# A change to a kernel

A Trainium2 kernel in raw Bass. Each change is traced through the code before it is run; then its result is given, and at the end why.

## The inputs

The reference program's inputs, by name, type and shape:

~~~text
x: float32 [1, 4096, 512]
ctx_1024: float32 [1, 3202, 512]
itok_BxS2_4_31999: int32 [1, 3202]
ctxb_2048x64: float32 [1, 3202, 64]
L0_xattn_A: float32 [64, 64]
L0_xattn_Bmat: float32 [512, 64]
L0_xattn_Cmat: float32 [64, 512]
L0_xattn_W_in: float32 [512, 512]
L0_xattn_b_in: float32 [512]
L0_xattn_W_qkv: float32 [1536, 512]
L0_xattn_b_qkv: float32 [1536]
L0_xattn_W_o: float32 [512, 512]
L0_xattn_b_o: float32 [512]
L0_xattn_W_prog: float32 [512, 64]
L0_xattn_b_prog: float32 [512]
L0_xattn_g1: float32 [512]
L0_xattn_beta1: float32 [512]
L0_xattn_g2: float32 [512]
L0_xattn_beta2: float32 [512]
~~~

## The kernel

This version passes the check below. Parts that the changes do not touch are left out, as marked.

~~~python
from contextlib import ExitStack
import concourse.bass as bass
from concourse import mybir
F32 = mybir.dt.float32
F32R = mybir.dt.float32r
I32 = mybir.dt.int32
ALU = mybir.AluOpType
ACT = mybir.ActivationFunctionType
AX_X = mybir.AxisListType.X
P = 128
T = 4096
KEYS = 3202
NT = -(-KEYS // P)
KPAD = NT * P
H = 512
FC = H // P
NH = 8
HD = H // NH
SD = 64
EPS = 1e-5
SCALE = HD ** -0.5
GT = 2
GW = GT * P
X_G = T // GW
# ... lines 25 to 28 left out
LN_SLOTS = 4
# ... lines 30 to 33 left out
UNITS = BLOCKS * PAIRS
NJ = NT // 2
# ... lines 36 to 40 left out
M_FIRST = NM + 2 * M_LEAD
def maxima_of(u, j):
    if u == 0:
        first, last = M_FIRST * j // NJ, M_FIRST * (j + 1) // NJ
    else:
        first = M_FIRST + 2 * (NJ * (u - 1) + j)
        last = first + 2
    return [(i // NM + 1, i % NM) for i in range(first, min(last, NM * (UNITS - 1)))]
# ... lines 49 to 54 left out
P_TILES = [t for t in range(NT) if t not in A_TILES + B_TILES]
# ... lines 56 to 61 left out
LCH = 16
NCH = T // LCH
WARM = 12
SCAN_FROM = LCH - WARM
SCAN_TO = 2 * LCH - 1
TOL2 = 2.0 ** -38
MOD_LO = 96
def wait(eng, sem, value):
    if value > 0:
        eng.wait_ge(sem, value)
def projected(n):
    return 4 * (n + 1) if n < X_G else 4 * X_G + 6 * (n + 1 - X_G)
def x_slot(n):
    return n % X_SLOTS if n < NG - 1 else (NG - 1 - 4) % X_SLOTS
def x_before(n):
    return n - X_SLOTS if n < NG - 1 else n - 4
def x_turn(n):
    return sum(x_slot(m) == x_slot(n) for m in range(n + 1))
def unit(w):
# ... lines 81 to 86 stand in the diff
    return 16 * ((len(A_TILES) + 1) * (u // 2) + A_TILES.index(t) + 1)
def b_sum(u, t):
    return 16 * (len(B_TILES) * u + B_TILES.index(t) + 1)
def build(nc, x, ctx, ctxb, w_qkv_t, w_o_t, w_in, bmat, w_prog_t, a_t, cmat, cols, bo_rows, b_prog, out):
    es = ExitStack()
    with es:
        base = -(-nc.sbuf_base // 32) * 32
        es.enter_context(nc.sbuf_tensor("arena", [P, 53200], F32))
        def at(name, shape, offset, dt=F32):
            return nc.alloc_sbuf_tensor_at(name, shape, dt, offset=base + 4 * offset)
        def sem(name):
            return es.enter_context(nc.semaphore(name))
# ... lines 99 to 102 left out
        o_scratch = nc.dram_tensor("o_scratch", [BLOCKS, 2, PAIRS, P, QB], F32).ap()
        VV = PAIRS * 2 * KPAD
        RR = VV + NT * H
        kk = at("kk", [P, PAIRS, 2, KPAD], 0, F32R)
        v = at("v", [P, NT, H], VV)
# ... lines 108 to 110 left out
        x_slots = [at("xs0", [P, GT, H], RR + 10240)] \
# ... lines 112 to 114 left out
        wkv = at("wkv", [P, 2, 2, FC, H], RR, F32R)
        n0 = at("n0", [P, 2, FC, GW], RR + 8192, F32R)
# ... lines 117 to 120 left out
        def q_stage(slot, lo):
            return kk[:, 1 + slot, lo, 0:FC * GW].rearrange("p (c k) -> p c k", c=FC)
        def n_part(slot, lo):
            return kk[:, :, lo, TAIL:KPAD] if slot else n0[:, lo]
        qh = [at("qh0", [P, QB], RR + 11264, F32R)] + [at(f"qh{i}", [P, QB], RR + QB * (i - 1), F32R) for i in (1, 2)]
        ql = [at(f"ql{i}", [P, QB], RR + 1024 + QB * i, F32R) for i in (0, 1)]
        sh = [at(f"sh{i}", [P, QB], RR + 2048 + QB * i, F32R) for i in (0, 1)]
        pt = [at(f"pt{i}", [P, 2 * QB], RR + 3072 + 2 * QB * i) for i in range(4)] \
            + [at(f"pt{i}", [P, 2 * QB], 2 * QB * (i - 4)) for i in (4, 5)]
        accp = [at(f"accp{i}", [P, 2 * QB], RR + 7168 + 2 * QB * i) for i in (0, 1)]
# ... lines 131 to 136 left out
        acca = [at("acca0", [P, 2 * QB], RR + 9216), at("acca1", [P, 2 * QB], 3072)]
        ost = at("ost", [P, 2, QB], RR + 10240, F32R)
        mxp = at("mxp", [P, QT, HD + 1], RR + 11776)
        mx_part = at("mx_part", [P, QT, 2, 7], RR + 12040)
        oraw = at("oraw", [P, QB], RR + 12096)
        lnb = at("lnb", [P, 64], RR + 12096)
        stats1 = lnb[:, 0:24].rearrange("p (t s) -> p t s", t=2 * GT)
        mv1 = lnb[:, 24:32].rearrange("p (t s) -> p t s", t=2 * GT)
        ve1 = lnb[:, 32:36]
        yi1 = lnb[:, 36:40].bitcast(I32)
        yb1 = lnb[:, 40:44]
        ya1 = lnb[:, 44:52].rearrange("p (s t) -> p s t", s=2)
        nmr1 = lnb[:, 52:60].rearrange("p (s t) -> p s t", s=2)
        ones_row = at("ones_row", [P, P], RR + 12608, F32R)
        ident = at("ident", [P, P], RR + 12736)
        ones = at("ones", [P, HD], RR + 12864)
# ... lines 153 to 165 stand in the diff
        wo_raw = at("wo_raw", [P, FC, H], 10752)
        wo_hl = at("wo_hl", [P, 2, FC, H], 12800, F32R)
        og = at("og", [P, OG_SLOTS, 2, FC, GW], 6656, F32R)
        xb = at("xb", [P, 2, GT, H], 16896)
        bo = at("bo", [P, H], 18944)
        bvb = at("bvb", [P, FC, P], 19456)
        x1_first = at("x1_first", [P, 10 * GT, H], 19968)
        x1_last = at("x1_last", [P, 6 * GT, H], 0)
        su = at("su", [P, T], 30208)
        su_seq = at("su_seq", [P, T], 10752)
        nt = at("nt", [P, 2, FC, GW], 34320)
# ... lines 177 to 179 left out
        def x1(d):
            return x1_first[:, GT * d:GT * (d + 1)] if d < 10 else x1_last[:, GT * (d - 10):GT * (d - 9)]
        u_high = at("u_high", [P, T], RR)
        c1 = at("c1", [P, H], RR + 8192, F32R)
        c2 = at("c2", [P, H], RR + 8704, F32R)
        s1 = at("s1", [P, 2, GW], RR + 9216, F32R)
        s2 = at("s2", [P, 2, GW], RR + 9728, F32R)
        cb_sb = at("cb_sb", [P, NT, SD], RR + 4608)
        wp_sb = at("wp_sb", [SD, H], RR + 6272)
        bp = at("bp", [1, H], RR + 6784)
        cb_sum = at("cb_sum", [P, SD], RR + 7296)
# ... lines 191 to 196 stand in the diff
        end1 = work[SD:2 * SD, 0:NCH]
        diff = work[SD:2 * SD, NCH:2 * NCH]
        ends = work[0:SD, 512:512 + NCH]
        bound = work[0:SD, 768:768 + NCH]
        excess = xn[0:SD, 0, 0, 0:NCH]
        u_tokens = u_low.rearrange("p (k c) -> p c k", c=NCH)
        uv_steps = su[:, :].rearrange("p (k c) -> p k c", c=NCH)
        v_steps = v_all.rearrange("p (k c) -> p k c", c=NCH)
        v_seq = su_seq[SD:2 * SD, :]
        u_steps = u_high[SD:2 * SD, :].rearrange("p (c k) -> p k c", k=LCH)
        s_steps = s_all[0:SD, :].rearrange("p (c k) -> p k c", k=LCH)
        g1, be1, g2, be2, bq, bk, bv_, bin_ = (col[:, i, :] for i in range(8))
        ps = es.enter_context(nc.psum_tensor("ps", [P, 8, 512], F32))
        cols_loaded = sem("cols_loaded"); w_loaded = [sem("wq_loaded"), sem("wk_loaded"), sem("wv_loaded")]
        win_loaded = sem("win_loaded")
        consts = sem("consts"); ones_set = sem("ones_set")
        bias_mm = sem("bias_mm"); bias_ready = sem("bias_ready")
        wu_mm = sem("wu_mm"); wu_raw = sem("wu_raw"); cu_mm = sem("cu_mm"); wu_ready = sem("wu_ready")
        wq_hi = sem("wq_hi"); wq_lo = sem("wq_lo"); w_scaled = sem("w_scaled"); wkv_hi = sem("wkv_hi"); wkv_lo = sem("wkv_lo")
        xs_loaded = [sem(f"xs_loaded_{i}") for i in range(X_SLOTS)]
        ln_step = sem("ln_step"); ln_ready = sem("ln_ready"); normed = sem("normed"); turned = sem("turned")
        n_hi = sem("n_hi"); n_ready = sem("n_ready"); proj_done = sem("proj_done")
        q_hi = sem("q_hi"); q_ready = sem("q_ready"); q_stored = [sem("q_stored_0"), sem("q_stored_1")]
        k_stored = sem("k_stored"); k_loaded = sem("k_loaded")
        v_ready = sem("v_ready"); k_hi = sem("k_hi"); k_ready = sem("k_ready")
        qh_loaded = [sem(f"qh_loaded_{i}") for i in range(3)]; ql_loaded = [sem(f"ql_loaded_{i}") for i in range(2)]
        max_done = sem("max_done"); max_taken = sem("max_taken"); max_ready = sem("max_ready")
        max_turned = sem("max_turned"); shift_ready = sem("shift_ready")
        scored = sem("scored"); sh_stored = sem("sh_stored"); shb_loaded = sem("shb_loaded")
        shifted = sem("shifted"); exped = sem("exped"); pv_done = sem("pv_done")
        added_a = [sem("added_a_0"), sem("added_a_1")]; added_b = sem("added_b"); added_p = sem("added_p"); sum_spread = sem("sum_spread")
        den_taken = sem("den_taken"); den8_loaded = sem("den8_loaded"); rden_ready = sem("rden_ready")
        rden_stored = sem("rden_stored"); rdenb_loaded = sem("rdenb_loaded"); o_taken = sem("o_taken"); o_scaled = sem("o_scaled")
        o_hi = sem("o_hi"); o_lo = sem("o_lo"); o_stored = sem("o_stored")
        wo_loaded = sem("wo_loaded"); bo_loaded = sem("bo_loaded"); wo_hi = sem("wo_hi"); wo_lo = sem("wo_lo")
        bvb_ready = sem("bvb_ready"); bo_mm = sem("bo_mm"); bo_ready = sem("bo_ready")
# ... lines 233 to 239 stand in the diff
        z_done = sem("z_done"); silu_done = sem("silu_done"); st_ready = sem("st_ready")
        u_low_ready = sem("u_low_ready"); v_cleared = sem("v_cleared"); v_started = sem("v_started"); seq_set = sem("seq_set"); seq_hi = sem("seq_hi"); seq_lo = sem("seq_lo"); cmp_step = sem("cmp_step"); sums_done = sem("sums_done"); flag_ready = sem("flag_ready"); tick = sem("tick")
        seq_z = sem("seq_z"); seq_silu = sem("seq_silu"); seq_st = sem("seq_st")
        s_hi = sem("s_hi"); s_lo = sem("s_lo"); f_done = sem("f_done"); f_added = sem("f_added"); stored = sem("stored")
        block = es.enter_context(nc.Block())
        def halves(ap):
            return ap.rearrange("p (c k) -> p c k", c=2)
        def scan_halves():
            return ((h, slice(h * NCH // 2, (h + 1) * NCH // 2)) for h in (0, 1))
        @block.sync
        def _(sp):
            def load_xs(n):
                wait(sp, turned, 2 * (x_before(n) + 1))
                src = x.rearrange("(g t p) f -> g p t f", p=P, t=GT)[n] if n < X_G \
                    else ctx.rearrange("(g t p) f -> g p t f", p=P, t=GT)[n - X_G]
                sp.dma_start(xs(n)[:, :, :], src).then_inc(xs_loaded[x_slot(n)], 16)
            def store_q(n):
                sp.wait_ge(q_ready, FC * (n + 1))
                b, half = n // 2, n % 2
                for lo in (0, 1):
                    sp.dma_start(q_scratch[b, lo].rearrange("c p k -> p c k")[:, :, half * GW:(half + 1) * GW],
# ... lines 261 to 267 left out
            def store_k(g):
                for p in (0, 1):
                    sp.wait_ge(k_ready, FC * g + (p + 1))
                    keys = slice(g * GW, (g + 1) * GW)
                    sp.dma_start(k_scratch[p][:, :, keys], kk[:, p, :, keys].bitcast(F32)).then_inc(k_stored, 16)
            def spread_shift(w):
# ... lines 274 to 276 left out
                wait(sp, shifted, tiles_added(w - 1))
                sp.dma_start(shb[w % 2][:, :, :], m_scratch[w % 2:w % 2 + 1].to_broadcast([P, 2, QB])).then_inc(shb_loaded, 16)
            def fold_den(u):
                sp.wait_ge(den_taken, u + 1)
# ... lines 281 to 283 left out
            def spread_rden(u):
# ... lines 285 to 287 left out
                wait(sp, o_scaled, u)
# ... lines 289 to 309 left out
            for n in range(X_SLOTS, NG):
# ... lines 311 to 313 left out
                if n == X_SLOTS + X_G + 1:
                    for half in (0, 1):
                        sp.wait_ge(q_stored[half], 32 * (X_G // 2))
# ... lines 317 to 330 left out
            def load_og(d):
                for lo in (0, 1):
                    src = o_scratch[d // 2, lo].rearrange("c p k -> p c k")[:, :, (d % 2) * GW:(d % 2 + 1) * GW]
                    sp.dma_start(og[:, d % OG_SLOTS, lo].bitcast(F32), src).then_inc(og_loaded[d % OG_SLOTS], 16)
# ... lines 335 to 338 left out
            for u in range(UNITS):
                wait(sp, scored, NT * u)
# ... lines 341 to 368 left out
            for d in range(2, X_G):
                if d >= OG_SLOTS:
                    sp.wait_ge(y_done, GT * (d - OG_SLOTS + 1))
# ... lines 372 to 374 left out
                sp.wait_ge(x1_ready, GT * (d - 1))
# ... lines 376 to 378 left out
                if d == 7:
                    sp.dma_start(cb_sb[:, :, :], ctxb).then_inc(mod_loaded, 16)
                    sp.dma_start(wp_sb[:, :], w_prog_t).then_inc(mod_loaded, 16)
                    sp.dma_start(bp[:, :], b_prog).then_inc(mod_loaded, 16)
                    sp.dma_start(c_aug[0:SD, :], cmat).then_inc(mod_loaded, 16)
                    for half in (0, 1):
                        sp.dma_start(at_sb[half * SD:(half + 1) * SD, :], a_t).then_inc(mod_loaded, 16)
# ... lines 386 to 389 left out
            for d in range(X_G):
                sp.wait_ge(f_added, GT * (d + 1))
                sp.dma_start(out.rearrange("(g t p) f -> g p t f", p=P, t=GT)[d],
                             x1(d)).then_inc(stored, 16)
            sp.wait_ge(stored, 16 * X_G)
        @block.gpsimd
        def _(pool):
# ... lines 397 to 422 left out
            def add_tile(u, t):
                n, acc = NT * u + t, accp[u % 2]
                pool.wait_ge(exped, n + 1)
                if t == 0:
                    wait(pool, added_a[u % 2], 16 * (len(A_TILES) + 1) * (u // 2))
                    nc.gpsimd.tensor_copy(acc[:, :], pt[n % PT_SLOTS][:, :]).then_inc(added_p, 1)
                else:
                    pool.wait_ge(added_p, p_sum(u, t) - 1)
                    nc.gpsimd.tensor_tensor(acc[:, :], acc[:, :], pt[n % PT_SLOTS][:, :], ALU.add).then_inc(added_p, 1)
            def send_a(u, t):
                n, acc = NT * u + t, acca[u % 2]
                pool.wait_ge(exped, n + 1)
                if t == A_TILES[0]:
                    wait(pool, sum_spread, u - 1)
                    nc.gpsimd.dma_start(acc[:, :], pt[n % PT_SLOTS][:, :]).then_inc(added_a[u % 2], 16)
                else:
                    pool.wait_ge(added_a[u % 2], a_sum(u, t) - 16)
                    nc.gpsimd.dma_start(acc[:, :], pt[n % PT_SLOTS][:, :], accum_op=ALU.add).then_inc(added_a[u % 2], 16)
            def send_b(u, t):
                n = NT * u + t
                pool.wait_ge(exped, n + 1)
                if t == B_TILES[0]:
                    wait(pool, added_p, P_SUMS * u)
                    nc.gpsimd.dma_start(accb[:, :], pt[n % PT_SLOTS][:, :]).then_inc(added_b, 16)
                else:
                    pool.wait_ge(added_b, b_sum(u, t) - 16)
                    nc.gpsimd.dma_start(accb[:, :], pt[n % PT_SLOTS][:, :], accum_op=ALU.add).then_inc(added_b, 16)
            def add_b(u):
# ... lines 451 to 453 left out
                nc.gpsimd.tensor_tensor(acc[:, :], acc[:, :], accb[:, :], ALU.add).then_inc(added_p, 1)
            def send_sum(u):
                pool.wait_ge(added_p, P_SUMS * (u + 1))
                pool.wait_ge(added_a[u % 2], a_sum(u, A_TILES[-1]))
                nc.gpsimd.dma_start(acca[u % 2][:, :], accp[u % 2][:, :], accum_op=ALU.add).then_inc(added_a[u % 2], 16)
            def scale_o(u):
                pool.wait_ge(rdenb_loaded, 32 * (u + 1))
                pool.wait_ge(o_taken, u + 1)
                nc.gpsimd.tensor_tensor(oraw[:, :], oraw[:, :], rdenb[:, :], ALU.mult).then_inc(o_scaled, 1)
# ... lines 463 to 465 left out
            def add_bias(d):
                pool.wait_ge(x2_loaded[d % 2], 16 * (d // 2 + 1))
                for t in range(GT):
                    ins = nc.gpsimd.tensor_tensor(xb[:, d % 2, t], xb[:, d % 2, t], bo[:, :], ALU.add)
                ins.then_inc(xb_ready, 1)
# ... lines 471 to 499 left out
        def _(act):
            def norm(n):
                act.wait_ge(ln_ready, n + 1)
                for t in range(GT):
                    ins = nc.scalar.activation(xs(n)[:, t], xs(n)[:, t], ACT.Identity,
                                               bias=nmr1[:, n // 2 % 2, n % 2 * GT + t:n % 2 * GT + t + 1],
# ... lines 506 to 514 left out
            def high_q(n, chunks):
                wait(act, q_stored[n % 2], 32 * (n // 2))
                if n == 0:
                    act.wait_ge(bias_ready, 1)
                for c in chunks:
                    act.wait_ge(proj_done, projected(n - 1) + (c + 1))
                    nc.scalar.activation(q_stage(n % 2, 0)[:, c], ps[:, 2 + c, 0:GW], ACT.Identity,
                                         bias=bqkv[:, 0, c:c + 1]).then_inc(q_hi, 1)
            def take_v(g, t):
                act.wait_ge(proj_done, projected(X_G + g - 1) + (1, 4)[t])
                nc.scalar.activation(v[:, GT * g + t], ps[:, 7, :], ACT.Copy).then_inc(v_ready, 1)
            def high_k(g, c):
                act.wait_ge(proj_done, projected(X_G + g - 1) + (2, 3, 5, 6)[c])
                nc.scalar.activation(kk[:, c, 0, g * GW:(g + 1) * GW], ps[:, 2 + c % 3, 0:GW], ACT.Identity,
                                     bias=bqkv[:, 1, c:c + 1]).then_inc(k_hi, 1)
            act.wait_ge(cols_loaded, 16)
            act.wait_ge(w_loaded[0], 16)
            for c in range(FC):
                nc.scalar.activation(wq(0)[:, c], w3[:, 0, c], ACT.Identity, scale=g1[:, c:c + 1]).then_inc(wq_hi, 1)
# ... lines 534 to 536 left out
            for n in range(NG):
# ... lines 538 to 543 left out
                if n < X_G:
                    high_q(n, range(2 if n == 0 else 0, FC))
                    if 5 <= n < 13:
                        w, c = divmod(n - 5, FC)
                        act.wait_ge(w_scaled, n - 4)
                        nc.scalar.activation(wkv[:, w, 0, c], w3[:, w + 1, c], ACT.Copy).then_inc(wkv_hi, 1)
                else:
# ... lines 551 to 556 left out
                    if g == 0:
                        for half in (0, 1):
                            act.wait_ge(q_stored[half], 32 * (X_G // 2))
# ... lines 560 to 569 left out
            def exp_tile(u, t):
# ... lines 571 to 575 left out
                if n >= PT_SLOTS:
# ... lines 577 to 580 left out
                    elif t_ in B_TILES:
# ... lines 582 to 584 left out
                elif n >= 4:
                    act.wait_ge(k_stored, 32 * C_G)
                b = 2 * (t % 2)
                src = ps[:, b:b + 2, :].rearrange("p a k -> p (a k)")
                if t == NT - 1:
                    nc.scalar.activation(pt[n % PT_SLOTS][:, :], src, ACT.Exp, bias=pad[:, 0:1], scale=SCALE)\
                        .then_inc(exped, 1)
                else:
                    nc.scalar.activation(pt[n % PT_SLOTS][:, :], src, ACT.Exp, scale=SCALE).then_inc(exped, 1)
            def take_o(u):
                act.wait_ge(pv_done, NT * (u + 1))
                wait(act, o_lo, u)
                nc.scalar.activation(oraw[:, :], ps[:, 6, :], ACT.Copy).then_inc(o_taken, 1)
            def take_den(u):
                act.wait_ge(sum_spread, u + 1)
                wait(act, den8_loaded, 64 * u)
                nc.scalar.activation(den_sb[0:97, 0:QB // 2], ps[0:97, 7, 0:QB // 2], ACT.Copy).then_inc(den_taken, 1)
            def high_o(u):
                act.wait_ge(o_scaled, u + 1)
                wait(act, o_stored, 16 * u)
                nc.scalar.activation(ost[:, 0], oraw[:, :], ACT.Copy).then_inc(o_hi, 1)
            shift(0)
            for u in range(UNITS):
                for j in range(NJ):
# ... lines 609 to 618 left out
                    if u == UNITS - 2 and j in (3, 5, 7, 9):
                        c = (j - 3) // 2
                        act.wait_ge(wo_loaded, 16)
                        nc.scalar.activation(wo_hl[:, 0, c], wo_raw[:, c], ACT.Copy).then_inc(wo_hi, 1)
            take_o(UNITS - 1)
            def norm2(d):
                act.wait_ge(ln2_ready, d + 1)
                wait(act, n2_turned, 2 * (d - 1))
                for t in range(GT):
                    ins = nc.scalar.activation(xn[:, d % 2, t], x1(d)[:, t], ACT.Identity,
                                               bias=nmr[:, d % LN_SLOTS, t:t + 1], scale=ya[:, d % LN_SLOTS, t:t + 1])
                ins.then_inc(normed2, 1)
            def take_n2(d):
# ... lines 632 to 673 stand in the diff
                for h, c in scan_halves():
                    act.wait_ge(z_done, 2 * (k - SCAN_FROM) + (h + 1))
                    z = ps[0:SD, h, 0:NCH // 2]
                    if k == LCH - 1:
                        n = min(c.stop + 1, NCH) - (c.start + 1)
                        nc.scalar.activation(v_steps[:, 0, c.start + 1:c.start + 1 + n], z[:, 0:n], ACT.Silu).then_inc(silu_done, 1)
                    else:
                        nc.scalar.activation(v_steps[:, (k + 1) % LCH, c], z, ACT.Silu).then_inc(silu_done, 1)
            def high_s(d):
                src = s_all[0:SD, d * GW:(d + 1) * GW]
                nc.scalar.activation(s1[0:SD, d % 2], src, ACT.Copy)
                return nc.scalar.activation(s2[0:SD, d % 2], src, ACT.Copy)
            act.wait_ge(st_ready, LCH)
# ... lines 687 to 690 left out
            with act.If(good == 0):
                nc.scalar.activation(su_seq[0:SD, :], u_high[SD:2 * SD, :], ACT.Copy).then_inc(seq_set, 1)
# ... lines 693 to 703 left out
        def _(dve):
            steps = [0]
            def link(ins):
                steps[0] += 1
                ins.then_inc(ln_step, 1)
                dve.wait_ge(ln_step, steps[0])
            def inverse_root(mv_, ve_, yi_, yb_, y, mean_rows, out, done, count):
                link(nc.vector.tensor_scalar(ve_, mv_, EPS, None, ALU.add))
                link(nc.vector.tensor_scalar(yi_, ve_.bitcast(I32), 1, None, ALU.logical_shift_right))
                link(nc.vector.tensor_scalar(y.bitcast(I32), yi_, -1, 0x5F3759DF, ALU.mult, ALU.add))
                for _ in range(3):
                    link(nc.vector.tensor_tensor(yb_, y, y, ALU.mult))
                    link(nc.vector.scalar_tensor_tensor(out=yb_, in0=yb_, scalar=-0.5,
                                                        in1=ve_, op0=ALU.mult, op1=ALU.mult))
                    link(nc.vector.scalar_tensor_tensor(out=y, in0=yb_, scalar=1.5,
                                                        in1=y, op0=ALU.add, op1=ALU.mult))
                nc.vector.scalar_tensor_tensor(out=out, in0=mean_rows, scalar=-1.0, in1=y,
                                               op0=ALU.mult, op1=ALU.mult).then_inc(done, count)
            def norm_stats(n, last):
                a = n % 2 * GT
                dve.wait_ge(xs_loaded[x_slot(n)], 16 * x_turn(n))
                for t in range(GT):
                    ins = nc.vector.bn_stats(stats1[:, a + t, :], xs(n)[:, t])
                if last:
                    link(ins)
            def norm_scale(first, last):
                a, b = first % 2 * GT, last % 2 * GT + GT
                wait(dve, normed, first // 2 * 2 - 2)
                for t in range(a, b):
                    ins = nc.vector.bn_aggr(mv1[:, t, :], stats1[:, t, :])
                link(ins)
# ... lines 735 to 749 stand in the diff
                    nc.vector.tensor_tensor(n_part(n % 2, 1)[:, 2 * k:2 * k + 2], halves(ps[:, k, :]),
                                            n_part(n % 2, 0)[:, 2 * k:2 * k + 2].bitcast(F32),
                                            ALU.subtract).then_inc(n_ready, 1)
            def low_q(n, chunks):
                for c in chunks:
                    dve.wait_ge(q_hi, FC * n + (c + 1))
                    nc.vector.scalar_tensor_tensor(out=q_stage(n % 2, 1)[:, c], in0=ps[:, 2 + c, 0:GW],
                                                   scalar=bqkv[:, 0, c:c + 1],
                                                   in1=q_stage(n % 2, 0)[:, c].bitcast(F32),
                                                   op0=ALU.add, op1=ALU.subtract).then_inc(q_ready, 1)
            def low_k(g):
                for c in range(FC):
                    dve.wait_ge(k_hi, FC * g + (c + 1))
                    nc.vector.scalar_tensor_tensor(out=kk[:, c, 1, g * GW:(g + 1) * GW], in0=ps[:, 2 + c % 3, 0:GW],
                                                   scalar=bqkv[:, 1, c:c + 1],
                                                   in1=kk[:, c, 0, g * GW:(g + 1) * GW].bitcast(F32),
                                                   op0=ALU.add, op1=ALU.subtract).then_inc(k_ready, 1)
            def take_max(w, m, i):
                if m == 0:
                    wait(dve, max_ready, w)
                dve.wait_ge(max_done, NM * w + (i + 1))
                src = ps[:, 5:7, :] if w == 0 else ps[:, 4:6, :]
                if m < NM - 2:
                    nc.vector.tensor_reduce(mx_part[:, m % QT, :, m // QT], src, AX_X, ALU.max).then_inc(max_taken, 1)
                else:
                    a = 2 * (m - (NM - 2))
                    nc.vector.tensor_reduce(mx_part[:, a:a + 2, :, 6].rearrange("p q h -> p h q"),
                                            src[:, :, 0:2 * TAIL_N].rearrange("p h (q k) -> p h q k", q=2),
                                            AX_X, ALU.max).then_inc(max_taken, 1)
            def row_max(w):
                dve.wait_ge(max_taken, NM * (w + 1))
                wait(dve, max_turned, w)
                nc.vector.tensor_reduce(mxp[:, :, 0:HD + 1:HD], mx_part[:, :, :, :], AX_X, ALU.max).then_inc(max_ready, 1)
# ... lines 783 to 793 left out
            nc.vector.tensor_tensor(bqkv[:, 0], ps[:, 7, 0:FC], bq, ALU.add).then_inc(bias_ready, 1)
# ... lines 795 to 797 left out
            for n in range(NG):
# ... lines 799 to 808 left out
                if n < X_G:
# ... lines 810 to 814 left out
                    if n == 4:
# ... lines 816 to 818 left out
                        nc.vector.tensor_tensor(w_u[:, :, :], w_u[:, :, :],
                                                g2.rearrange("p (c o) -> p c o", o=1).to_broadcast([P, FC, SD]),
                                                ALU.mult).then_inc(wu_ready, 1)
                    if n == 5:
                        dve.wait_ge(bias_mm, 3)
                        nc.vector.tensor_tensor(bqkv[:, 1:3], ps[:, 7, FC:3 * FC].rearrange("p (w c) -> p w c", w=2),
                                                col[:, 5:7, :], ALU.add).then_inc(bias_ready, 1)
# ... lines 826 to 835 left out
            def add_shift(u, t):
# ... lines 837 to 839 left out
                dve.wait_ge(scored, NT * u + t)
                nc.vector.tensor_tensor(ps[:, b:b + 2, :], ps[:, b:b + 2, :], shb[u % 2][:, :, :], ALU.add)\
                    .then_inc(shifted, 1)
            def invert(u):
                dve.wait_ge(den8_loaded, 64 * (u + 1))
                wait(dve, rden_stored, 16 * u)
# ... lines 846 to 850 left out
            for u in range(UNITS):
                for j in range(NJ):
# ... lines 853 to 863 left out
                    if u == UNITS - 1 and j < 3:
                        low_wo(j)
                    if u == UNITS - 1 and j == 4:
                        nc.vector.tensor_copy(bvb[:, :, :], bqkv[:, 2, :].rearrange("p (c o) -> p c o", o=1)
                                              .to_broadcast([P, FC, P])).then_inc(bvb_ready, 1)
                    if u == UNITS - 1 and j == 5:
                        low_wo(3)
                    if u == UNITS - 1 and j == 8:
# ... lines 872 to 912 stand in the diff
            dve.wait_ge(cmp_step, 2)
            nc.vector.scalar_tensor_tensor(out=bound, in0=ends, scalar=-TOL2, in1=ends,
                                           op0=ALU.mult, op1=ALU.mult).then_inc(cmp_step, 1)
            for k in range(LCH):
                dve.wait_ge(silu_done, 2 * (WARM + k))
                if k == LCH - 1:
                    nc.vector.tensor_tensor(diff, v_steps[:, k, :], end1, ALU.subtract).then_inc(cmp_step, 1)
                nc.vector.tensor_tensor(s_steps[:, k, :], v_steps[:, k, :], u_steps[:, k, :], ALU.add).then_inc(st_ready, 1)
# ... lines 921 to 923 left out
            nc.vector.tensor_reduce(flag_f[:, 0:1], ps[0:1, 2, 0:NCH], AX_X, ALU.max).then_inc(cmp_step, 1)
# ... lines 925 to 928 left out
            with dve.If(good == 0):
# ... lines 930 to 932 left out
                nc.vector.tensor_tensor(s_all[0:SD, :], v_seq, u_high[SD:2 * SD, :], ALU.add).then_inc(seq_st, 1)
                dve.wait_ge(seq_st, 1)
                for d in (0, 1):
                    dve.wait_ge(seq_hi, d + 1)
                    nc.vector.tensor_tensor(s1[SD:2 * SD, d], s_all[0:SD, d * GW:(d + 1) * GW],
                                            s1[0:SD, d].bitcast(F32), ALU.subtract).then_inc(seq_lo, 1)
            for d in range(X_G):
                for t in range(GT):
                    dve.wait_ge(f_done, GT * d + (t + 1))
                    nc.vector.tensor_tensor(x1(d)[:, t, :], ps[:, 4 + 2 * (d % 2) + t, :],
                                            x1(d)[:, t, :], ALU.add).then_inc(f_added, 1)
        @block.tensor
        def _(pe):
            mm = nc.tensor.matmul
            PASSES = [(k, a, b) for k in range(FC) for a, b in ((0, 0), (0, 1), (1, 0))]
            def turn(n):
                pe.wait_ge(normed, n + 1)
                wait(pe, n_ready, 2 * n)
                for c in range(FC):
                    for t in range(GT):
                        ins = nc.tensor.transpose(ps[:, c // 2, (c % 2) * GW + t * P:(c % 2) * GW + (t + 1) * P],
# ... lines 954 to 956 left out
            def bias(w, columns):
                pe.wait_ge(w_loaded[w], 16)
                for m in columns:
                    for k in range(FC):
                        ins = mm(ps[:, 7, FC * w + m:FC * w + m + 1], w3[:, w, k, m * P:(m + 1) * P], be1[:, k:k + 1],
# ... lines 962 to 964 left out
            def project_q(n, chunks):
                pe.wait_ge(n_ready, 2 * (n + 1))
                for c in chunks:
                    wait(pe, q_ready, FC * (n - 1) + (c + 1))
# ... lines 969 to 972 left out
            def project_v(n, t):
                g = n - X_G
                wait(pe, v_ready, GT * g + t)
# ... lines 976 to 979 left out
            def project_k(n, c):
# ... lines 981 to 983 left out
                wait(pe, k_ready, FC * g + 1 if c == 3 else FC * (g - 1) + (4, 2, 3)[c])
# ... lines 985 to 988 left out
            def maxima(w, m, i):
                wait(pe, max_taken, NM * w + i)
# ... lines 991 to 1008 left out
            def turn_max(w):
                pe.wait_ge(max_ready, w + 1)
                wait(pe, den_taken, w - 1)
# ... lines 1012 to 1019 left out
            for n in range(NG):
# ... lines 1021 to 1049 left out
                else:
# ... lines 1051 to 1059 left out
                    if g >= 2:
                        wait(pe, k_ready, FC * (2 * ((g - 2) // 2) + 1) + PAIR_ORDER[0] + 1)
# ... lines 1062 to 1076 left out
            def open_tile(u, t):
# ... lines 1078 to 1080 left out
                wait(pe, exped, NT * u + t - 1)
# ... lines 1082 to 1106 left out
            def pv(u, t):
                n, p = NT * u + t, unit(u)[1]
                if t == 0:
                    wait(pe, o_taken, u)
# ... lines 1111 to 1116 left out
            def spread_sum(u):
# ... lines 1118 to 1120 left out
                for i in range(4):
                    ins = mm(ps[32 * i:32 * (i + 1), 7, 0:QB // 2], ones[:, 0:32],
                             acca[u % 2][:, i * QB // 2:(i + 1) * QB // 2], start=True, stop=True)
                ins.then_inc(sum_spread, 1)
            def bias_o():
# ... lines 1126 to 1128 left out
                for k in range(FC):
                    ins = mm(ps[:, 4, :], bvb[:, k, :], wo_raw[:, k, :], start=(k == 0), stop=(k == FC - 1))
                ins.then_inc(bo_mm, 1)
            for u in range(UNITS):
                ahead = u + 1 < UNITS
                for j in range(NJ):
# ... lines 1135 to 1157 left out
                    elif u > 0:
                        pv(u - 1, NT - 2)
                        pv(u - 1, NT - 1)
# ... lines 1161 to 1164 left out
            pv(UNITS - 1, NT - 2)
            pv(UNITS - 1, NT - 1)
            def project(d, t):
                pe.wait_ge(og_loaded[d % OG_SLOTS], 32 * (d // OG_SLOTS + 1))
                wait(pe, x1_ready, GT * (d - 1) + (t + 1))
                rows = slice(t * P, (t + 1) * P)
                for i, (k, a, b) in enumerate(PASSES):
                    ins = mm(ps[:, 2 + t, :], og[:, d % OG_SLOTS, a, k, rows], wo_hl[:, b, k],
                             start=(i == 0), stop=(i == len(PASSES) - 1))
# ... lines 1174 to 1194 stand in the diff
            pe.wait_ge(bo_ready, 1)
            for d in range(OG_SLOTS):
                project(d, 0)
                project(d, 1)
# ... lines 1199 to 1221 stand in the diff
                    wait(pe, silu_done, 2 * (k - 1 - SCAN_FROM) + (h + 1))
                    mm(ps[0:SD, h, 0:NCH // 2], at_sb[:, :], uv_steps[:, k % LCH, c], start=True, stop=True)\
                        .then_inc(z_done, 1)
            pe.wait_ge(cmp_step, 3)
            mm(ps[0:1, 2, 0:NCH], ones[0:SD, 0:1], bound, start=True, stop=False)
            pe.wait_ge(cmp_step, 5)
            pe.wait_ge(cmp_step, 3)
            mm(ps[0:1, 2, 0:NCH], ones[0:SD, 0:1], excess, start=False, stop=True).then_inc(sums_done, 1)
            pe.wait_ge(flag_ready, 1)
            good = pe.value_load(flag[0:1, 0:1], min_val=0, max_val=1)
            with pe.If(good == 0):
                pe.wait_ge(seq_set, 2)
                mm(ps[0:SD, 0, 0:1], at_sb[:, :], su_seq[:, 0:1], start=True, stop=True).then_inc(seq_z, 1)
                with pe.Fori(1, T - 1) as n:
                    pe.wait_ge(seq_silu, n)
                    pe.sem_inc(tick, 1)
                    mm(ps[0:SD, 0, 0:1], at_sb[:, :], su_seq[:, bass.ds(n, 1)], start=True, stop=True)\
# ... lines 1239 to 1241 left out
            for d in range(X_G):
                pe.wait_ge(s_lo, d + 1)
                for t in range(GT):
                    wait(pe, f_added, GT * (d - 2) + (t + 1))
                    b = 4 + 2 * (d % 2) + t
                    mm(ps[:, b, :], s1[:, d % 2, t * P:(t + 1) * P], c1[:, :], start=True, stop=False)
                    mm(ps[:, b, :], s2[0:MOD_LO + 1, d % 2, t * P:(t + 1) * P], c2[0:MOD_LO + 1, :], start=False, stop=True)\
                        .then_inc(f_done, 1)
def kernel(**inputs):
# ... lines 1251 to 1259 left out
    arrays = {
        "x": g["x"].reshape(T, H),
        "ctx": padded(g["ctx_1024"].reshape(KEYS, H)),
        "ctxb": padded(g["ctxb_2048x64"].reshape(KEYS, SD)).reshape(NT, P, SD).transpose(1, 0, 2),
# ... lines 1264 to 1283 left out
~~~

## The check

Each version is built for the chip and then run in the instruction-level simulator with its race detector on. The run must end, and the outputs must be finite and agree with the reference within bounds. A version can fail by a data race, a semaphore race, a deadlock, NaN or inf, wrong values, a read of memory that it has not written, or a refusal by the build. The simulator fills memory that was never written with NaN and refuses most reads of bytes that still belong to an earlier tile.

## Change 1, to the kernel above

~~~diff
--- before.py
+++ after.py
@@ -81,6 +81,10 @@
     return w % BLOCKS, PAIR_ORDER[w // BLOCKS]
 def k_slot(w):
     return PAIRS - 2 + w // BLOCKS % 2
+def turned_bank(d):
+    return 4 * (1 - d % 2)
+def u_bank(i):
+    return 7 if i == X_G // 2 - 1 else 6
 def p_sum(u, t):
     return P_SUMS * u + P_TILES.index(t) + 1
 def a_sum(u, t):
@@ -153,13 +157,14 @@
         w_u = at("w_u", [P, FC, SD], RR + 12928)
         col = at("col", [P, 8, FC], RR + 13184)
         small = at("small", [P, 48], RR + 13216)
-        stats = small[:, 0:12].rearrange("p (t s) -> p t s", t=GT)
-        mv = small[:, 12:16].rearrange("p (t s) -> p t s", t=GT)
-        ve = small[:, 16:18]
-        yi = small[:, 18:20].bitcast(I32)
         ya = at("ya", [P, LN_SLOTS, GT], RR + 11776)
-        yb = small[:, 24:26]
         nmr = at("nmr", [P, LN_SLOTS, GT], RR + 11784)
+        ln2 = at("ln2", [P, 56], RR + 11792)
+        stats2 = ln2[:, 0:24].rearrange("p (t s) -> p t s", t=2 * GT)
+        mv2 = ln2[:, 24:32].rearrange("p (t s) -> p t s", t=2 * GT)
+        ve2 = ln2[:, 32:36]
+        yi2 = ln2[:, 36:40].bitcast(I32)
+        yb2 = ln2[:, 40:44]
         cu = [small[0:SD, 30:31], small[SD:2 * SD, 30:31]]
         pad = small[:, 31:32]
         bqkv = small[:, 32:44].rearrange("p (w c) -> p w c", w=3)
@@ -191,6 +196,7 @@
         c_aug = at("c_aug", [SD + 1, H], RR + 7360)
         at_sb = at("at_sb", [P, SD], RR + 7872)
         mean = at("mean", [SD, 1], RR + 8000)
+        cb_sum2 = at("cb_sum2", [P, SD], RR + 8032)
         flag_f = at("flag_f", [1, 2], RR + 8008)
         flag = at("flag", [1, 1], RR + 8016, I32)
         u_low, v_all = su[0:SD, 0:T], su[SD:2 * SD, 0:T]
@@ -233,7 +239,7 @@
         og_loaded = [sem(f"og_loaded_{i}") for i in range(OG_SLOTS)]; x2_loaded = [sem("x2_loaded_0"), sem("x2_loaded_1")]
         xb_ready = sem("xb_ready"); y_done = sem("y_done"); x1_ready = sem("x1_ready")
         ln2_ready = sem("ln2_ready"); normed2 = sem("normed2"); n2_turned = sem("n2_turned"); n2t_ready = sem("n2t_ready")
-        u_done = sem("u_done"); u_ready = sem("u_ready")
+        u_done = sem("u_done"); u_ready = sem("u_ready"); u_low_tail = sem("u_low_tail"); u_high_tail = sem("u_high_tail")
         mod_loaded = sem("mod_loaded"); cb_summed = sem("cb_summed"); mean_mm = sem("mean_mm"); mean_ready = sem("mean_ready")
         mod_mm = sem("mod_mm"); mod_ready = sem("mod_ready")
         c_cleared = sem("c_cleared"); c_hi = sem("c_hi"); c_ready = sem("c_ready")
@@ -632,42 +638,45 @@
                 wait(act, u_done, d // 2)
                 for k in (0, 1):
                     act.wait_ge(n2_turned, 2 * d + (k + 1))
-                    nc.scalar.activation(nt[:, d % 2, 2 * k:2 * k + 2], halves(ps[:, 4 + k, :]), ACT.Copy)\
+                    nc.scalar.activation(nt[:, d % 2, 2 * k:2 * k + 2], halves(ps[:, turned_bank(d) + k, :]), ACT.Copy)\
                         .then_inc(n2t_ready, 1)
+            def take_u_low(i, a):
+                d = 2 * i + a
+                return nc.scalar.activation(u_tokens[:, d * GW // LCH:(d + 1) * GW // LCH, :],
+                                            ps[SD * a:SD * (a + 1), u_bank(i), 0:GW].rearrange("p (c k) -> p c k", k=LCH),
+                                            ACT.Identity, bias=cu[a])
             def take_u(i):
                 act.wait_ge(u_done, i + 1)
                 for a in (0, 1):
-                    d = 2 * i + a
-                    ins = nc.scalar.activation(u_tokens[:, d * GW // LCH:(d + 1) * GW // LCH, :],
-                                               ps[SD * a:SD * (a + 1), 6, 0:GW].rearrange("p (c k) -> p c k", k=LCH),
-                                               ACT.Identity, bias=cu[a])
+                    ins = take_u_low(i, a)
                 ins.then_inc(u_low_ready, 1)
                 for a in (0, 1):
                     d = 2 * i + a
-                    ins = nc.scalar.activation(u_high[SD:2 * SD, d * GW:(d + 1) * GW], ps[SD * a:SD * (a + 1), 6, 0:GW],
+                    ins = nc.scalar.activation(u_high[SD:2 * SD, d * GW:(d + 1) * GW], ps[SD * a:SD * (a + 1), u_bank(i), 0:GW],
                                                ACT.Identity, bias=cu[a])
                 ins.then_inc(u_ready, 1)
             norm2(0)
             for d in range(X_G):
                 if d + 1 < X_G:
                     norm2(d + 1)
-                if d > 0 and d % 2 == 0:
+                if 0 < d < X_G - 2 and d % 2 == 0:
                     take_u(d // 2 - 1)
                 take_n2(d)
                 if d == 0:
                     take_den(UNITS - 1)
                 if d == 6:
                     high_o(UNITS - 1)
-                if d == 12:
+                if d == 8:
                     act.wait_ge(v_cleared, 1)
                     nc.scalar.activation(v_steps[:, SCAN_FROM, :], v_steps[:, 0, :], ACT.Silu).then_inc(v_started, 1)
-                if d == 13:
+                if d == 11:
                     act.wait_ge(mod_ready, 1)
                     act.wait_ge(c_cleared, 1)
                     for rows in (slice(0, SD), slice(SD, 2 * SD)):
                         nc.scalar.activation(c1[rows, :], c_aug[0:SD, :], ACT.Copy)
                     nc.scalar.activation(c2[SD:SD + 1, :], c_aug[SD:SD + 1, :], ACT.Copy).then_inc(c_hi, 1)
-            take_u(X_G // 2 - 1)
+            act.wait_ge(u_done, X_G // 2)
+            take_u_low(X_G // 2 - 1, 0).then_inc(u_low_ready, 1)
             for k in range(SCAN_FROM, SCAN_TO):
                 if k == SCAN_TO - 1:
                     act.wait_ge(cmp_step, 2)
@@ -735,15 +744,6 @@
                 slot = first // 2 % 2
                 inverse_root(mv1[:, a:b, 1], ve1[:, a:b], yi1[:, a:b], yb1[:, a:b], ya1[:, slot, a:b],
                              mv1[:, a:b, 0], nmr1[:, slot, a:b], ln_ready, last + 1 - first)
-            def layernorm(slot, src, done):
-                for t in range(GT):
-                    ins = nc.vector.bn_stats(stats[:, t, :], src(t))
-                link(ins)
-                for t in range(GT):
-                    ins = nc.vector.bn_aggr(mv[:, t, :], stats[:, t, :])
-                link(ins)
-                inverse_root(mv[:, :, 1], ve[:, :], yi[:, :], yb[:, :], ya[:, slot, :],
-                             mv[:, :, 0], nmr[:, slot, :], done, 1)
             def low_n(n):
                 for k in (0, 1):
                     dve.wait_ge(n_hi, 2 * n + (k + 1))
@@ -872,41 +872,89 @@
                         dve.wait_ge(bo_mm, 1)
                         dve.wait_ge(bo_loaded, 16)
                         nc.vector.tensor_tensor(bo[:, :], ps[:, 4, :], bo[:, :], ALU.add).then_inc(bo_ready, 1)
-            def project(d):
-                dve.wait_ge(xb_ready, d + 1)
+            def add_x(d, t):
+                if t == 0:
+                    dve.wait_ge(xb_ready, d + 1)
+                dve.wait_ge(y_done, GT * d + (t + 1))
+                nc.vector.tensor_tensor(x1(d)[:, t, :], ps[:, 2 + t, :], xb[:, d % 2, t], ALU.add)\
+                    .then_inc(x1_ready, 1)
+            def norm2_stats(d):
+                dve.wait_ge(x1_ready, GT * (d + 1))
+                a = d % 2 * GT
                 for t in range(GT):
-                    dve.wait_ge(y_done, GT * d + (t + 1))
-                    nc.vector.tensor_tensor(x1(d)[:, t, :], ps[:, 2 + t, :], xb[:, d % 2, t], ALU.add)\
-                        .then_inc(x1_ready, 1)
-                dve.wait_ge(x1_ready, GT * (d + 1))
-                wait(dve, normed2, d - LN_SLOTS + 1)
-                layernorm(d % LN_SLOTS, lambda t: x1(d)[:, t, :], ln2_ready)
+                    ins = nc.vector.bn_stats(stats2[:, a + t, :], x1(d)[:, t, :])
+                link(ins)
+                for t in range(GT):
+                    ins = nc.vector.bn_aggr(mv2[:, a + t, :], stats2[:, a + t, :])
+                link(ins)
+            def norm2_scale(first, last):
+                wait(dve, normed2, last - LN_SLOTS + 1)
+                a, b = first % 2 * GT, (last % 2 + 1) * GT
+                slots = slice(first % LN_SLOTS, last % LN_SLOTS + 1)
+                inverse_root(mv2[:, a:b, 1], ve2[:, a:b], yi2[:, a:b], yb2[:, a:b],
+                             ya[:, slots, :].rearrange("p s t -> p (s t)"), mv2[:, a:b, 0],
+                             nmr[:, slots, :].rearrange("p s t -> p (s t)"), ln2_ready, last + 1 - first)
+            def sum_ctx(half, dst):
+                nc.vector.tensor_reduce(dst[:, :], cb_sb[:, half * (NT // 2):(half + 1) * (NT // 2), :].rearrange("p t s -> p s t"),
+                                        AX_X, ALU.add).then_inc(cb_summed, 1)
+            def take_u_low(i, a):
+                d = 2 * i + a
+                return nc.vector.tensor_scalar(u_tokens[:, d * GW // LCH:(d + 1) * GW // LCH, :],
+                                               ps[SD * a:SD * (a + 1), u_bank(i), 0:GW].rearrange("p (c k) -> p c k", k=LCH),
+                                               cu[a], None, ALU.add)
+            def take_u_high(i):
+                for a in (0, 1):
+                    d = 2 * i + a
+                    ins = nc.vector.tensor_scalar(u_high[SD:2 * SD, d * GW:(d + 1) * GW],
+                                                  ps[SD * a:SD * (a + 1), u_bank(i), 0:GW], cu[a], None, ALU.add)
+                ins.then_inc(u_high_tail, 1)
+            add_x(0, 0)
             for d in range(X_G):
-                project(d)
-                if d == 5:
+                add_x(d, 1)
+                norm2_stats(d)
+                if d + 1 < X_G - 1:
+                    add_x(d + 1, 0)
+                if d >= X_G - 2:
+                    norm2_scale(d, d)
+                elif d % 2:
+                    norm2_scale(d - 1, d)
+                if d + 1 == X_G - 1:
+                    add_x(d + 1, 0)
+                if d == 4:
+                    nc.vector.memset(v_steps[:, 0, :], 0.0).then_inc(v_cleared, 1)
+                if d == 6:
                     invert(UNITS - 1)
-                if d == 11:
-                    dve.wait_ge(o_scaled, UNITS)
-                if d == 10:
-                    dve.wait_ge(mod_loaded, 16 * 6)
+                if d == 7:
+                    dve.wait_ge(o_taken, UNITS)
+                    dve.wait_ge(den_taken, UNITS)
                     nc.vector.memset(c2[SD:MOD_LO + 1].bitcast(F32), 0.0)
                     nc.vector.memset(s2[SD:MOD_LO + 1].bitcast(F32), 1.0).then_inc(c_cleared, 1)
-                    nc.vector.tensor_reduce(cb_sum[:, :], cb_sb[:, :, :].rearrange("p t s -> p s t"), AX_X, ALU.add)\
-                        .then_inc(cb_summed, 1)
-                if d == 12:
+                if d == 8:
+                    dve.wait_ge(mod_loaded, 16 * 6)
+                    sum_ctx(0, cb_sum)
+                if d == 9:
+                    sum_ctx(1, cb_sum2)
+                if d == 10:
                     dve.wait_ge(mean_mm, 1)
                     nc.vector.tensor_scalar(mean[:, :], ps[0:SD, 7, 0:1], 1.0 / KEYS, None, ALU.mult)\
                         .then_inc(mean_ready, 1)
                 if d == 12:
-                    nc.vector.memset(v_steps[:, 0, :], 0.0).then_inc(v_cleared, 1)
-                if d == 14:
                     dve.wait_ge(mod_mm, 1)
                     nc.vector.tensor_tensor(c_aug[SD:SD + 1, :], ps[0:1, 7, :], bp[:, :], ALU.add).then_inc(mod_ready, 1)
+            dve.wait_ge(u_done, X_G // 2 - 1)
+            dve.wait_ge(o_scaled, UNITS)
+            take_u_low(X_G // 2 - 2, 0)
+            take_u_low(X_G // 2 - 2, 1).then_inc(u_low_tail, 1)
+            take_u_high(X_G // 2 - 2)
             dve.wait_ge(c_hi, 1)
             nc.vector.tensor_tensor(c2[0:SD], c_aug[0:SD, :], c1[0:SD].bitcast(F32), ALU.subtract)
             nc.vector.tensor_tensor(c2[MOD_LO:MOD_LO + 1], c_aug[SD:SD + 1, :], c2[SD:SD + 1].bitcast(F32),
                                     ALU.subtract).then_inc(c_ready, 1)
-            dve.wait_ge(u_ready, X_G // 2)
+            dve.wait_ge(u_done, X_G // 2)
+            take_u_low(X_G // 2 - 1, 1).then_inc(u_low_tail, 1)
+            take_u_high(X_G // 2 - 1)
+            dve.wait_ge(u_ready, X_G // 2 - 2)
+            dve.wait_ge(u_high_tail, 2)
             dve.wait_ge(silu_done, 2 * (WARM - 1))
             nc.vector.tensor_copy(end1, v_steps[:, LCH - 1, :]).then_inc(cmp_step, 1)
             nc.vector.tensor_tensor(ends, v_steps[:, LCH - 1, :], u_steps[:, LCH - 1, :], ALU.add).then_inc(cmp_step, 1)
@@ -1174,21 +1222,23 @@
                 ins.then_inc(y_done, 1)
             def turn2(d):
                 pe.wait_ge(normed2, d + 1)
-                wait(pe, n2t_ready, 2 * d)
+                wait(pe, n2t_ready, 2 * (d - 1))
                 for c in range(FC):
                     for t in range(GT):
-                        ins = nc.tensor.transpose(ps[:, 4 + c // 2, (c % 2) * GW + t * P:(c % 2) * GW + (t + 1) * P],
+                        ins = nc.tensor.transpose(ps[:, turned_bank(d) + c // 2, (c % 2) * GW + t * P:(c % 2) * GW + (t + 1) * P],
                                                   xn[:, d % 2, t, c * P:(c + 1) * P], ident[:, :])
                     if c % 2:
                         ins.then_inc(n2_turned, 1)
             def finish(i):
                 pe.wait_ge(n2t_ready, 4 * (i + 1))
-                wait(pe, u_ready, i)
+                wait(pe, u_ready, min(i, X_G // 2 - 2))
                 if i == 0:
                     pe.wait_ge(o_taken, UNITS)
+                if i == X_G // 2 - 1:
+                    pe.wait_ge(mod_ready, 1)
                 for k in range(FC):
                     for a in (0, 1):
-                        ins = mm(ps[SD * a:SD * (a + 1), 6, 0:GW], w_u[:, k, :], nt[:, a, k],
+                        ins = mm(ps[SD * a:SD * (a + 1), u_bank(i), 0:GW], w_u[:, k, :], nt[:, a, k],
                                  start=(k == 0), stop=(k == FC - 1))
                 ins.then_inc(u_done, 1)
             pe.wait_ge(wo_lo, FC)
@@ -1199,23 +1249,27 @@
             for d in range(X_G):
                 if d + OG_SLOTS < X_G:
                     project(d + OG_SLOTS, 0)
-                if d > 0 and d % 2 == 0:
+                if 0 < d < X_G - 2 and d % 2 == 0:
                     finish(d // 2 - 1)
                 if d + OG_SLOTS < X_G:
                     project(d + OG_SLOTS, 1)
                 turn2(d)
+                if d == X_G - 2:
+                    finish(d // 2 - 1)
                 if d == 0:
                     spread_sum(UNITS - 1)
-                if d == 8:
-                    pe.wait_ge(cb_summed, 1)
+                if d == 7:
+                    pe.wait_ge(cb_summed, 2)
                     pe.wait_ge(den_taken, UNITS)
-                    mm(ps[0:SD, 7, 0:1], cb_sum[:, :], ones[:, 0:1], start=True, stop=True).then_inc(mean_mm, 1)
-                if d == 10:
+                    mm(ps[0:SD, 7, 0:1], cb_sum[:, :], ones[:, 0:1], start=True, stop=False)
+                    mm(ps[0:SD, 7, 0:1], cb_sum2[:, :], ones[:, 0:1], start=False, stop=True).then_inc(mean_mm, 1)
+                if d == 9:
                     pe.wait_ge(mean_ready, 1)
                     mm(ps[0:1, 7, :], mean[:, :], wp_sb[:, :], start=True, stop=True).then_inc(mod_mm, 1)
             finish(X_G // 2 - 1)
             pe.wait_ge(mod_loaded, 16 * 6)
-            pe.wait_ge(u_low_ready, X_G // 2)
+            pe.wait_ge(u_low_ready, X_G // 2 - 1)
+            pe.wait_ge(u_low_tail, 2)
             pe.wait_ge(v_started, 1)
             for k in range(SCAN_FROM, SCAN_TO):
                 for h, c in scan_halves():
~~~

### Trace

1. The diff, in order.
 - `turned_bank`, `u_bank`: even d gives PSUM banks 4 and 5, odd d gives 0 and 1; u uses bank 6, and bank 7 for i=7.
 - `ln2` at RR+11792, 56 words, replaces the norm scratch in `small`.
 - `cb_sum2` at RR+8032, 64 words.
 - New semaphores `u_low_tail`, `u_high_tail`.
 - ScalarE: `take_u` only for i=0..5, then `take_u_low(7, 0)`; `v_started` moves from d=12 to 8, c1/c2 from 13 to 11.
 - VectorE: `layernorm` gives way to `add_x`, `norm2_stats`, `norm2_scale`; it takes u for i=6 and half of 7; the invert, clears, sums and mod step move.
 - TensorE: `turn2` wait loosened, `finish(6)` moved after `turn2(14)`, mean at d=7, mod at d=9, new waits before the scan.

2. Sizes. X_G=16, NT=26, FC=4. OG_SLOTS is left out, but `og` at 6656 takes 2048 words per slot, and `if d >= OG_SLOTS` inside `range(2, X_G)` only has a purpose above 2. Three slots end at 12800, just over `wo_raw` and short of `wo_hl`, which stays live. So 3 is taken.

3. `ln2` spans 11792..11848: after `nmr` (ends 11792), inside `mxp` (11776..12036). `mxp` is last read by TensorE in `turn_max`; the first `bn_stats` follows `x1_ready`, hence `y_done`, hence those transposes. Fields 0:24, 24:32, 32:36, 36:40, 40:44 fit. `cb_sum2` spans 8032..8096, past `flag` (8016) and before c1 (8192), inside `accp0`, whose last reader is the unit-30 sum DMA; VectorE has waited `den_taken` for UNITS. Both are free.

4. Pairing. For d=0,1 `norm2_scale(0, 1)` uses a:b=0:4 and slots 0:2, and adds 2 to `ln2_ready`. For (2,3): slots 2:4. For (12,13): waits `normed2` 10, slots 0 and 1, formerly of 8 and 9. For (14,14): a:b=0:2, slot 2, waits 11. For (15,15): 2:4, slot 3, waits 12. Total increments 16. Each arithmetic step on shared scratch is linked, so read-after-write on VectorE, which the Trainium skill (VectorE: DVE Perf Modes) says is not safe by itself, has its wait.

5. Does `add_x(d+1, 0)` ahead of the scale close a cycle? At odd m, `add_x(m+1, 0)` needs `project(m+1, 0)`, in TensorE iteration m-2, ahead of `turn2(m-2)`. The latest turn before it is `turn2(m-3)`, which needs only `normed2` m-2, from earlier scales. First trips: d=1 needs `project(2, 0)`, issued before the loop. Middle: m=9 needs `project(10, 0)`, iteration 7. Projection itself waits `x1_ready` 2(d-1)+t+1, met by `add_x(d-1, t)`. No cycle.

6. The mean wait is tight: TensorE at d=7 waits `cb_summed` 2, given on VectorE at d=9, after `add_x(10, 0)`. With three slots `project(10, ·)` is issued in iteration 7 before this wait, so VectorE gets there; `norm2_scale(8, 9)` wants `normed2` 6. With two slots it would hang; step 2 tells against that. Mean: `mean_ready` at VectorE d=10 needs `project(11, 0)`, iteration 8; TensorE waits at 9. Mod: VectorE d=12 needs `project(13, 0)`, iteration 10; ScalarE waits for `mod_ready` at d=11, after `take_n2(11)`. Closed.

7. End of the turns. `turn2(d)` waits `n2t_ready` 2(d-1), which is `take_n2(d-2)`, the last reader of the same banks. Then `finish(6)` sits after `turn2(14)`: that turn waits 26; `finish(6)` waits 28 and `u_ready` 6 (`take_u(5)`, ScalarE d=12). `take_n2(14)` waits `u_done` 7, so `nt` slot 0 is not overwritten early. `take_n2(15)` follows; `finish(7)` waits 32 and `mod_ready`, freeing bank 7. No loop.

8. Banks 0 and 1: `turn2(1)` comes after the last pv, hence after the last exp reads. The scan writes them after `finish(7)`, whose `n2t_ready` 32 covers `take_n2(15)`. Bank 4 is covered by `bo_ready`.

9. Counts for u. `u_low_ready`: 6 + 1 = 7, waited 7. `u_low_tail`: (6,1) and (7,1) give 2. `u_high_tail`: 2. `u_ready`: 6, waited 6. i=6 covers groups 12 and 13, i=7 covers 14 and 15; every low and high column has one writer. ScalarE's c 224..239 and VectorE's 240..255 interleave in address but share no byte.

10. Bank 7 at i=7: ScalarE reads partitions 0..63, VectorE first 64..127, then `take_u_high(7)` reads 0..63 with nothing ordering it after ScalarE. Is it a collision? The Trainium skill (PSUM — Partial Sum Buffer) says ScalarE-read with VectorE-read on one bank and quadrant collides. Two reads change no bytes, and whether the check reports a read pair does not follow from the code. This remains a real risk. VectorE's first read stands ahead of it, so overlap in time is narrow at most.

11. Moved waits. `o_scaled` left VectorE's d=11, where it stood before x1(12). Now `add_x(12, 0)` needs `project(12, 0)`, iteration 9, after `turn2(8)`, which needs `norm2(8)` at ScalarE d=7; `high_o` at d=6 had waited `o_scaled` UNITS. So x1(12) onward stays ordered. The clears at d=7 stand on `den_taken`: c2 lies over `accp1`, s2 over `acca0`, both consumed by then.

12. `invert` moved from d=5 to d=6, after `add_x(7, 0)`, which needs the loads of group 7 and `add_bias(7)`. The SP and GpSimd positions that wait on `rden_ready` and call `scale_o(31)` are left out; a wait placed before group 7 would hang, but no printed line shows one.

13. `v_cleared` at d=4 writes over v's old bytes after the last pv, by `y_done`. The new VectorE `tensor_scalar` calls have one PSUM tensor, an SBUF [64,1] scalar on the same partitions and an SBUF output: legal. The bank 7 accumulation of two mean matmuls starts and stops properly, and 13+13 tiles cover the context.

14. Weighing: no certain fault is found. Risks are the unordered read pair on bank 7 and the unseen queue positions of step 12. The riskiest new access is `finish(7)` writing bank 7, closed by `pe.wait_ge(mod_ready, 1)`. The forecast is a pass, with the bank conflict as the main doubt.

Verdict before the run: it passes the check (chance of passing: 69 in 100).

### Result

The version failed with a data race.

~~~text
PsumBankConflict: PSUM bank conflict (core 0): Activation READ(ps) and the earlier DVE READ(ps) both use PSUM bank 7, partitions 0-31, and nothing orders them: the earlier instruction is DVE instruction #2028 and engine Activation is only synchronized with DVE instructions through #2020.
Prior Instruction I-12788 : DVE TensorScalarPtr out=[dt.float32@u_high_116_set+265728:[[4096, 64], [1, 256]]] in=[dt.float32@ps_set+3584:[[4096, 64], [1, 256]], dt.float32@small_98_set+30:[[48, 64], [1, 1]]] op0=AluOpType.add reverse0=False op1=AluOpType.bypass reverse1=False apply_transpose=False is_tensor_scalar_addr=False is_scalar_tensor_tensor=False is_tensor_tensor_scan=False negate_second_output=False 
Current Instruction I-8480 : ACT Activation wait:S[u_done]>=8 out=[dt.float32@su_110_set+224:[[4096, 64], [1, 16], [256, 16]]] in=[dt.float32@ps_set+3584:[[4096, 64], [1, 256]], dt.float32@small_98_set+30:[[48, 64], [1, 1]], 1, 0] func=ActivationFunctionType.Identity  update:S[u_low_ready]++1
~~~

## Trying a fix

Step 10 found it: offset 3584 of `ps` is 7·512, bank 7, and `u_high` column 3584 is group 14, so DVE #2028 is `take_u_high(7)` with a=0, beside ScalarE's `take_u_low(7, 0)`. VectorE must wait for that read; `u_low_ready` 7 marks it.

~~~diff
--- before.py
+++ after.py
@@ -953,4 +953,5 @@
             dve.wait_ge(u_done, X_G // 2)
             take_u_low(X_G // 2 - 1, 1).then_inc(u_low_tail, 1)
+            dve.wait_ge(u_low_ready, X_G // 2 - 1)
             take_u_high(X_G // 2 - 1)
             dve.wait_ge(u_ready, X_G // 2 - 2)
~~~

`u_low_ready` gets six increments from `take_u` and a seventh from `take_u_low(7, 0)`, so 7 means ScalarE has finished with bank 7. That instruction waits only for `u_done` 8, which TensorE gives without VectorE's later work, so no cycle arises. VectorE's preceding read stays on partitions 64 to 127, other quadrants. i=6 is read by VectorE alone. What remains is a hidden fault in the scan or the modulation rows, whose overlays are partly left out. Chance of passing: 86 in 100.

The patched version passed the check.

The run bears the cause out: with `dve.wait_ge(u_low_ready, X_G // 2 - 1)` ahead of `take_u_high(7)` the check reports no fault. The patched version was not run on a chip. The patch cures the fault and keeps the change's split of the work. The a=1 read, on partitions 64 to 127, now also stands behind the wait, though it did not conflict with ScalarE's read.

## Why change 1 failed

The Trainium skill (PSUM — Partial Sum Buffer) decides it: two engines on one bank and 32-partition quadrant at once collide, reads against reads included. Before the change `take_u` read both halves on ScalarE alone, in one queue, so no second engine read bank 6, where u then stood, for u.

A chip would be exposed: the measurements there give status 1004 and wrong data in colliding reads. Whether these two overlap in a given execute was not measured.

The trace in hindsight. Step 10 found the exact pair and asked the right question, then went wrong: "Two reads change no bytes, and whether the check reports a read pair does not follow from the code." The rule it had just cited counts read against read as a collision. Its "overlap in time is narrow at most" is beside the point, since the check asks for an order, and nothing ordered the pair. Step 14 then weighed a certain fault as a doubt and forecast a pass.

Step 1 has a smaller slip. Its "half of 7" is short: for i=7 VectorE takes one low half but both high halves, since `take_u_high` loops over a=0 and a=1. Step 5's "needs only" is short too: `turn2(m-3)` also waits for `n2t_ready` 2(m-4). Earlier scales feed that wait as well, so the conclusion of step 5 holds.

To carry over. When two of TensorE, ScalarE and VectorE use one PSUM bank, check that semaphores order every pair of their accesses to the same 32-partition quadrant, directly or through a chain, two reads included; a shared wait on the producer does not order the readers.
